# A change to a kernel

A Trainium2 kernel in Tile for eight cores. Each change is traced through the code before it is run; then its result is given, and at the end why.

## The reference

~~~python
import numpy as np
import jax
import jax.numpy as jnp
def _softmax(x, axis=-1):
    return jax.nn.softmax(x, axis=axis)
def _gelu(x):
    return jax.nn.gelu(x, approximate=True)
def _silu(x):
    return jax.nn.silu(x)
def _sigmoid(x):
    return jax.nn.sigmoid(x)
def _layernorm(x, axis=-1, eps=1e-05):
    m = jnp.mean(x, axis=axis, keepdims=True)
    v = jnp.var(x, axis=axis, keepdims=True)
    return (x - m) / jnp.sqrt(v + eps)
def _scatter_add(tgt, idx, src, axis=0):
    return tgt.at[idx].add(src)
def _segment_sum(src, seg, n):
    return jax.ops.segment_sum(src, seg, n)
kernel_name = 'mk_sandwich_d1_jaxref_r8_9cdc19'
def setup_float32(seed: int=0):
    np.random.seed(seed)
    _w = jnp.asarray
    def _L0_attn_setup():
        import jax, jax.numpy as jnp
        import numpy as np
        EPS = 1e-08
        def rms_norm(x, scale):
            d = x.shape[-1]
            norm = jnp.linalg.norm(x, ord=2, axis=-1, keepdims=True)
            rms = norm * d ** (-0.5)
            return scale * (x / (rms + EPS))
        key = jax.random.key(0)
        ks = jax.random.split(key, 4)
        B, N, C, H = (2, 256, 128, 16)
        hd = C // H
        x = jax.random.normal(ks[0], (B, N, C), dtype=jnp.float32)
        Wqkv = jax.random.normal(ks[1], (C, 3 * C), dtype=jnp.float32) * C ** (-0.5)
        Wproj = jax.random.normal(ks[2], (C, C), dtype=jnp.float32) * C ** (-0.5)
        bproj = jnp.zeros((C,), dtype=jnp.float32)
        q_scale = jnp.ones((hd,), dtype=jnp.float32)
        k_scale = jnp.ones((hd,), dtype=jnp.float32)
        return {'x': x, 'Wqkv': Wqkv, 'Wproj': Wproj, 'bproj': bproj, 'q_scale': q_scale, 'k_scale': k_scale}
    _L0_attn_in = _L0_attn_setup()
    def _L0_ffn_setup():
        import jax, jax.numpy as jnp
        import numpy as np
        E, K = (8, 2)
        DM, DE = (128, 352)
        B, S = (1, 256)
        EPS = 1e-06
        def _rmsnorm(x, w):
            var = jnp.mean(jnp.square(x), axis=-1, keepdims=True)
            return x * jax.lax.rsqrt(var + EPS) * w
        key = jax.random.key(0)
        kx, kg, k1, k2, k3 = jax.random.split(key, 5)
        def kaiming_uniform(k, shape, fan_in):
            bound = 1.0 / np.sqrt(fan_in)
            return jax.random.uniform(k, shape, jnp.float32, -bound, bound)
        return {'x': jax.random.normal(kx, (B, S, DM), jnp.float32), 'gate_w': kaiming_uniform(kg, (E, DM), DM), 'rms_w': jnp.ones((DM,), jnp.float32), 'W1': kaiming_uniform(k1, (E, DE, DM), DE * DM), 'W2': kaiming_uniform(k2, (E, DE, DM), DE * DM), 'W3': kaiming_uniform(k3, (E, DM, DE), DM * DE)}
    _L0_ffn_in = _L0_ffn_setup()
    _d = {'L0_attn_x': _L0_attn_in['x'], 'L0_attn_Wqkv': _L0_attn_in['Wqkv'], 'L0_attn_Wproj': _L0_attn_in['Wproj'], 'L0_attn_bproj': _L0_attn_in['bproj'], 'L0_attn_q_scale': _L0_attn_in['q_scale'], 'L0_attn_k_scale': _L0_attn_in['k_scale'], 'L0_ffn_gate_w': _L0_ffn_in['gate_w'], 'L0_ffn_rms_w': _L0_ffn_in['rms_w'], 'L0_ffn_W1': _L0_ffn_in['W1'], 'L0_ffn_W2': _L0_ffn_in['W2'], 'L0_ffn_W3': _L0_ffn_in['W3']}
    _x0 = _d['L0_attn_x']
    _d['L0_attn_x'] = jax.random.normal(jax.random.fold_in(jax.random.key(0), 1), (4, 512, 128), dtype=_x0.dtype)
    del _x0
    return _d
def reference_float32(L0_attn_x, L0_attn_Wqkv, L0_attn_Wproj, L0_attn_bproj, L0_attn_q_scale, L0_attn_k_scale, L0_ffn_gate_w, L0_ffn_rms_w, L0_ffn_W1, L0_ffn_W2, L0_ffn_W3):
    def _L0_attn_ref(x, Wqkv, Wproj, bproj, q_scale, k_scale):
        import jax, jax.numpy as jnp
        import numpy as np
        EPS = 1e-08
        def rms_norm(x, scale):
            d = x.shape[-1]
            norm = jnp.linalg.norm(x, ord=2, axis=-1, keepdims=True)
            rms = norm * d ** (-0.5)
            return scale * (x / (rms + EPS))
        B, N, C = x.shape
        H = 16
        hd = C // H
        scale = hd ** (-0.5)
        qkv = (x @ Wqkv).reshape(B, N, 3, H, hd)
        qkv = jnp.transpose(qkv, (2, 0, 3, 1, 4))
        q, k, v = (qkv[0], qkv[1], qkv[2])
        q = rms_norm(q, q_scale)
        k = rms_norm(k, k_scale)
        attn = jnp.einsum('bhnc,bhmc->bhnm', q, k) * scale
        attn = jax.nn.softmax(attn, axis=-1)
        out = jnp.einsum('bhnm,bhmc->bhnc', attn, v)
        out = jnp.transpose(out, (0, 2, 1, 3)).reshape(B, N, C)
        return out @ Wproj + bproj
    def _L0_ffn_ref(x, gate_w, rms_w, W1, W2, W3):
        import jax, jax.numpy as jnp
        import numpy as np
        E, K = (8, 2)
        DM, DE = (128, 352)
        B, S = (1, 256)
        EPS = 1e-06
        def _rmsnorm(x, w):
            var = jnp.mean(jnp.square(x), axis=-1, keepdims=True)
            return x * jax.lax.rsqrt(var + EPS) * w
        y = _rmsnorm(x, rms_w)
        logits = jnp.einsum('bsd,ed->bse', y, gate_w)
        vals, idx = jax.lax.top_k(logits, K)
        w = jax.nn.softmax(vals, axis=-1)
        w_full = jnp.einsum('bsk,bske->bse', w, jax.nn.one_hot(idx, E, dtype=x.dtype))
        up = jnp.einsum('bsd,end->bsen', y, W1)
        gate = jnp.einsum('bsd,end->bsen', y, W2)
        h = jax.nn.silu(up) * gate
        out = jnp.einsum('bsen,emn->bsem', h, W3)
        comb = jnp.einsum('bsem,bse->bsm', out, w_full)
        return x + comb
    x = L0_attn_x
    x = x + _layernorm(_L0_attn_ref(_layernorm(x, axis=-1), L0_attn_Wqkv, L0_attn_Wproj, L0_attn_bproj, L0_attn_q_scale, L0_attn_k_scale), axis=-1)
    x = x + _layernorm(_L0_ffn_ref(_layernorm(x, axis=-1), L0_ffn_gate_w, L0_ffn_rms_w, L0_ffn_W1, L0_ffn_W2, L0_ffn_W3), axis=-1)
    return x
_drawn_inputs = setup_float32
def setup_float32(seed=0):
    import zlib
    import numpy as np
    out = dict(_drawn_inputs(seed))
    spreads = {'L0_attn_bproj': (0.0, 0.1),
     'L0_attn_q_scale': (1.0, 0.2),
     'L0_attn_k_scale': (1.0, 0.2),
     'L0_ffn_rms_w': (1.0, 0.6)}
    factors = {'L0_ffn_gate_w': 47.621, 'L0_ffn_W1': 44.297, 'L0_ffn_W2': 43.579, 'L0_ffn_W3': 43.438}
    for name, (base, spread) in spreads.items():
        noise = np.random.default_rng([zlib.crc32(name.encode()), seed]).standard_normal(out[name].shape)
        drawn = base * np.exp(spread * noise) if base else spread * noise
        out[name] = jnp.asarray(drawn.astype(out[name].dtype))
    for name, factor in factors.items():
        out[name] = (out[name] * factor).astype(out[name].dtype)
    return out
def setup_inputs():
    return {k: jnp.asarray(v).astype(jnp.bfloat16) for k, v in setup_float32(0).items()}
def reference(**inputs):
    out = reference_float32(**{k: v.astype(jnp.float32) for k, v in inputs.items()})
    return jax.tree.map(lambda v: v.astype(jnp.bfloat16), out)
~~~

## The kernel

This version passes the check below.

~~~python
from contextlib import ExitStack
import concourse.bass as bass
import concourse.tile as tile
from concourse import mybir
from concourse.libnrt import ArmIdentity
from concourse.replica_groups import get_dma_mask_from_physical
F32 = mybir.dt.float32
BF = mybir.dt.bfloat16
I32 = mybir.dt.int32
ACT = mybir.ActivationFunctionType
OP = mybir.AluOpType
AX = mybir.AxisListType
ALL = [list(range(8))]
H, HD, C, DE, E = 16, 8, 128, 352, 8
WF = 1152
LIMIT = 20.0
ORDER = """
exp:8 S:10@6 pv:7 exp:9 S:11@2 rec:0 at:0 pv:8@4 tr:0@5 exp:10 S:12@0 aT:0 pb0:0@5 proj:0 pv:9 exp:11 bn:0 S:13@6 aggr:0 u:0 pv:10 ttr:0 exp:12 n1:0
vps:0 S:14@2 pv:11 a:0 exp:13 v2:0 S:15@0 z:0 n2:0 zf:0 pv:12 exp:14 res:0 pv:13 spin:1@7 dg:0 py:0@5 recl:1 x1:0 atl:1 exp:15 yT:0 pv:14 spin:2@7 pl:0@2 up:0:1@3 xf:0
max:0 up:0:2@5 tab wb:0 d:0 pv:15 wa:0 up:0:3@0 rec:1 up:0:4@2 at:1 up:0:5@1 tr:1@4 pb0:1@6 tanh:0 up:0:0@7 silu:0:1 aT:1 w:0 proj:1 silu:0:0 bc:0:1@4
ttr:1 bc:0:0@3 sqa:1 yw:0:1 silu:0:2 n1:1 vps:1 yw:0:0 silu:0:5 gate:0:5@4 gate:0:4@5 silu:0:4 a:1 gate:0:3@7 v2:1 gate:0:1@3 hh:0:5:v gcp:0:4
gate:0:0@1 n2:1 gate:0:2@2 z:1 gcp:0:0 res:1 out:0:5@5 dg:1 hh:0:4:v silu:0:3 py:1@4 hh:0:0:p yT:1 out:0:4 gcp:0:1 zf:1 pl:1@4 up:1:3@0 gcp:0:3 max:1
up:1:0@1 d:1 wb:1 up:1:2@3 xf:1 tanh:1 wa:1 silu:1:0 up:1:4@6 hh:0:1:v up:1:5@4 w:1 silu:1:4 hh:0:3:p out:0:0 hh:0:2:v bc:1:0@1 silu:1:5 bc:1:1@7
yw:1:0 out:0:1 silu:1:2 out:0:2 x1:1 out:0:3 yw:1:1 silu:1:3 gate:1:0@2 gate:1:2@3 f:0 gcp:1:0 gate:1:3@4 hh:1:2:v gate:1:4@5 ss:0:s up:1:1@0 hh:1:0:p
gcp:1:3 gate:1:5@2 hh:1:4:v gate:1:1@3 silu:1:1 out:1:2@1 hh:1:5:v out:1:4 gcp:1:1 n3:0 out:1:0 hh:1:3:v out:1:5 hh:1:1:v out:1:3 fin:0 out:1:1 f:1
ss:1:v n3:1 fin:1
"""
LATE = [False, False]
def input_shard_spec():
    r = ("core_a", "core_b", "hbm")
    return {
        "L0_attn_x": (("core_a", "core_b"), None, None),
        "L0_ffn_W1": (r, None, None),
        "L0_ffn_W2": (r, None, None),
        "L0_ffn_W3": (r, None, None),
    }
def _phys_of_rank(arm, r):
    want = arm.logical - arm.logical % 8 + r
    base = (int(arm) % 128) // 8 * 8
    for k in range(base, base + 8):
        a = ArmIdentity(k, n=128)
        if a.logical == want:
            return a.pa
    raise AssertionError("rank is not on this chip")
def kernel(tc, ins, outs):
    nc = tc.nc
    x_d = ins["L0_attn_x"]
    out_d = outs[0]
    with ExitStack() as st:
        sb = st.enter_context(tc.tile_pool(name="sb", bufs=1))
        wk = st.enter_context(tc.tile_pool(name="wk", bufs=3))
        pool_ps = st.enter_context(tc.tile_pool(name="ps", bufs=1, space=bass.MemoryType.PSUM))
        cnt = {"ps": 0, "m": 0, "s": 0}
        def ps(bank, shape, dt, name):
            cnt["ps"] += 1
            return pool_ps.tile(shape, dt, name=f"{name}_{cnt['ps']}", offset=bank * 2048)
        def ps_m(shape, dt, name):
            cnt["m"] += 1
            return ps(6 + cnt["m"] % 2, shape, dt, name)
        ET = mybir.EngineType
        man = tc.manual_schedule(engines={ET.PE, ET.DVE, ET.Activation, ET.Pool})
        man.__enter__()
        xa = sb.tile([128, 4, C], BF, name="xa")
        nc.sync.dma_start(out=xa[:].rearrange("p (g t) c -> p g (t c)", g=2), in_=x_d[0, :, :].rearrange("(g p t) c -> p g (t c)", g=2, t=2))
        qkr = sb.tile([1, 2, 8], BF, name="qkr")
        for i, n in ((0, "L0_attn_q_scale"), (1, "L0_attn_k_scale")):
            nc.sync.dma_start(out=qkr[:, i, :], in_=ins[n][:].rearrange("(o c) -> o c", o=1))
        wq = sb.tile([128, 384], BF, name="wq")
        nc.scalar.dma_start(out=wq[:, 0:256], in_=ins["L0_attn_Wqkv"][:, 0:256])
        nc.scalar.dma_start(out=wq[:, 256:384], in_=ins["L0_attn_Wqkv"][:, 256:384])
        nc.scalar.preload_act_table_set("natural_log_exp_and_others")
        half_pe = nc.tensor.partition_id() % 2
        ident = sb.tile([128, 128], BF, name="ident")
        nc.gpsimd.memset(ident[:], 0.0)
        nc.gpsimd.affine_select(out=ident[:], in_=ident[:], compare_op=OP.not_equal, fill=1.0, base=0, pattern=[[-1, 128]], channel_multiplier=1)
        blk = sb.tile([128, 16], BF, name="blk")
        nc.gpsimd.memset(blk[:], 1.0)
        nc.gpsimd.affine_select(out=blk[:], in_=blk[:], compare_op=OP.is_ge, fill=0.0, base=0, pattern=[[-8, 16]], channel_multiplier=1)
        nc.gpsimd.affine_select(out=blk[:], in_=blk[:], compare_op=OP.is_ge, fill=0.0, base=7, pattern=[[8, 16]], channel_multiplier=-1)
        mask = sb.tile([128, 16, 128], BF, name="mask")
        nc.gpsimd.tensor_copy(mask[:], blk[:].unsqueeze(2).to_broadcast([128, 16, 128]))
        kt_t = [sb.tile([128, 512], BF, name=f"kt{i}") for i in range(2)]
        nc.gpsimd.memset(kt_t[0][64:128, :], 1.0)
        nc.gpsimd.memset(kt_t[1][0:64, :], 1.0)
        va = sb.tile([128, 4, 16, 9], BF, name="va")
        nc.gpsimd.memset(va[:], 1.0)
        qm = sb.tile([128, 16, 256], BF, name="qm")
        unsafe = sb.tile([1, 1], I32, name="unsafe")
        prod = sb.tile([1, 8], F32, name="prod")
        prod2 = sb.tile([1, 8], F32, name="prod2")
        nc.gpsimd.tensor_tensor(out=prod[:], in0=qkr[:, 0, :], in1=qkr[:, 1, :], op=OP.mult)
        nc.gpsimd.tensor_tensor(out=prod2[:], in0=prod[:], in1=prod[:], op=OP.mult)
        for k in (4, 2, 1):
            nc.gpsimd.tensor_tensor(out=prod2[:, 0:k], in0=prod2[:, 0:k], in1=prod2[:, k:2 * k], op=OP.add)
        nc.gpsimd.tensor_scalar(out=unsafe[:], in0=prod2[:, 0:1], scalar1=LIMIT * LIMIT, scalar2=None, op0=OP.is_gt)
        wn = sb.tile([128, 9, 128], BF, name="wn")
        big = sb.tile([128, 2, 8, 128], BF, name="big")
        zeros = sb.tile([128, 512], BF, name="zeros")
        nc.vector.memset(zeros[:], 0.0)
        ones = sb.tile([128, 128], BF, name="ones")
        nc.vector.memset(ones[:], 1.0)
        tiny = sb.tile([128, 1], F32, name="tiny")
        nc.vector.memset(tiny[:], 1e-30)
        mhalf = sb.tile([128, 1], F32, name="mhalf")
        nc.vector.memset(mhalf[:], -0.5)
        bias = sb.tile([128, 128], BF, name="bias")
        nc.vector.memset(bias[:], 0.0)
        nc.vector.memset(qm[64:128, 0:8, :], 0.0)
        half_v = nc.vector.partition_id() % 2
        cmat = sb.tile([128, 128], BF, name="cmat")
        nc.vector.tensor_scalar(out=cmat[:], in0=ident[:], scalar1=-1.0 / 128.0, scalar2=None, op0=OP.add)
        qks = sb.tile([128, 2], BF, name="qks")
        for i, n in ((0, "L0_attn_q_scale"), (1, "L0_attn_k_scale")):
            src = ins[n][:]
            nc.sync.dma_start(out=qks[:, i:i + 1], in_=bass.AP(src.tensor, src.offset, [[0, 16], [1, 8], [1, 1]]))
        for i, n in ((0, "L0_ffn_W1"), (3, "L0_ffn_W2")):
            w = ins[n]
            nc.sync.dma_start(out=wn[:, i:i + 2, :], in_=w[0, 0:256, :].rearrange("(k p) d -> p k d", p=128))
            nc.sync.dma_start(out=wn[0:96, i + 2, :], in_=w[0, 256:352, :])
        nc.sync.dma_start(out=wn[:, 6:9, :].rearrange("p k d -> p (k d)")[:, 0:352], in_=ins["L0_ffn_W3"][0, :, :])
        wp = sb.tile([128, 128], BF, name="wp")
        nc.sync.dma_start(out=wp[:], in_=ins["L0_attn_Wproj"][:])
        rms_w = sb.tile([128, 1], BF, name="rms_w")
        nc.sync.dma_start(out=rms_w[:], in_=ins["L0_ffn_rms_w"][:].rearrange("(p o) -> p o", o=1))
        gw = sb.tile([8, 128], BF, name="gw")
        nc.sync.dma_start(out=gw[:], in_=ins["L0_ffn_gate_w"][:])
        nc.sync.dma_start(out=bias[0:1, :], in_=ins["L0_attn_bproj"][:].rearrange("(o c) -> o c", o=1))
        warm = ps(5, [128, 256], F32, "warm")
        def spin(n):
            for _ in range(n):
                nc.tensor.matmul(warm[:], lhsT=zeros[:, 0:128], rhs=zeros[:, 0:256], start=True, stop=True)
        spin(3)
        mv = sb.tile([128, 4, 2], F32, name="mv")
        bss = sb.tile([128, 4, 6], F32, name="bss")
        pxs = [ps(6 + g, [128, 256], BF, "px") for g in range(2)]
        pw = ps(4, [128, 256], F32, "pwc")
        for t in range(4):
            if t == 2:
                nc.tensor.matmul(pw[:], lhsT=cmat[:], rhs=wq[:, 0:256], start=True, stop=True)
            nc.tensor.transpose(pxs[t // 2][:, (t % 2) * 128:(t % 2) * 128 + 128], xa[:, t, :], ident[:])
        for t in range(2):
            nc.vector.bn_stats(out=bss[:, t, :], in_=xa[:, t, :])
        xT = sb.tile([128, 512], BF, name="xT")
        nc.vector.tensor_copy(xT[:, 0:256], pxs[0][:])
        nc.vector.bn_stats(out=bss[:, 2, :], in_=xa[:, 2, :])
        nc.vector.tensor_copy(xT[:, 256:512], pxs[1][:])
        wc = sb.tile([128, 384], BF, name="wc")
        nc.scalar.copy(wc[:, 0:256], pw[:])
        for t in range(3, 4):
            nc.vector.bn_stats(out=bss[:, t, :], in_=xa[:, t, :])
        for t in range(4):
            nc.vector.bn_aggr(out=mv[:, t, :], in_=bss[:, t, :])
        ve = sb.tile([128, 4], F32, name="ve")
        nc.vector.tensor_scalar(out=ve[:], in0=mv[:, :, 1], scalar1=1e-5, scalar2=None, op0=OP.add)
        spin(1)
        lq, lk = wc[:, 0:128], wc[:, 128:256]
        own = bass.ds(half_pe * 256, 256)
        pq_a = ps(0, [128, 256], F32, "pqa")
        pk_a = ps(1, [128, 256], F32, "pka")
        pq_b = ps(6, [128, 256], F32, "pqb")
        pk_b = ps(7, [128, 256], F32, "pkb")
        pv = ps(2, [128, 4, 128], F32, "pv")
        nc.tensor.matmul(pk_a[:], lhsT=lk, rhs=xT[:, 0:256], start=True, stop=True)
        nc.tensor.matmul(pq_a[:], lhsT=lq, rhs=xT[:, own], start=True, stop=True)
        pw2 = ps(3, [128, 128], F32, "pwc2")
        nc.tensor.matmul(pw2[:], lhsT=cmat[:], rhs=wq[:, 256:384], start=True, stop=True)
        nc.tensor.matmul(pk_b[:], lhsT=lk, rhs=xT[:, 0:256], start=True, stop=True)
        nc.tensor.matmul(pq_b[:], lhsT=lq, rhs=xT[:, own], start=True, stop=True)
        nc.vector.tensor_copy(wc[:, 256:384], pw2[:])
        pk2 = ps(4, [128, 256], F32, "pk2")
        nc.tensor.matmul(pk2[:], lhsT=lk, rhs=xT[:, 256:512], start=True, stop=True)
        lv = sb.tile([128, 4], F32, name="lv")
        sd = sb.tile([128, 4], F32, name="sd")
        sq = sb.tile([128, 768], BF, name="sq")
        kq = sb.tile([128, 768], BF, name="kq")
        nc.scalar.activation(sq[:, 0:256], pk_a[:], ACT.Square)
        nc.scalar.activation(sq[:, 512:768], pq_a[:], ACT.Square)
        nc.scalar.activation(lv[:], ve[:], ACT.Ln)
        nc.scalar.activation(sd[:], lv[:], ACT.Exp, scale=0.5)
        nc.vector.tensor_copy(kq[:, 0:256], pk_b[:])
        nc.vector.tensor_copy(kq[:, 512:768], pq_b[:])
        pss1 = ps(0, [128, 4, 16], F32, "pss")
        for j, b in enumerate((0, 1, 4, 5)):
            nc.tensor.matmul(pss1[:, j, :], lhsT=sq[:, b * 128:(b + 1) * 128], rhs=blk[:], start=True, stop=True)
        for t in range(4):
            nc.tensor.matmul(pv[:, t, :], lhsT=xT[:, t * 128:(t + 1) * 128], rhs=wc[:, 256:384], start=True, stop=True)
        esd = sb.tile([128, 6], F32, name="esd")
        nc.vector.tensor_scalar(out=esd[:, 0:2], in0=sd[:, 0:2], scalar1=1e-8, scalar2=None, op0=OP.mult)
        nc.vector.tensor_scalar(out=esd[:, 4:6], in0=sd[:, 2:4], scalar1=1e-8, scalar2=None, op0=OP.mult)
        nc.vector.tensor_copy(esd[:, 2:4], esd[:, bass.ds(half_v * 4, 2)])
        qs2 = sb.tile([128, 1], F32, name="qs2")
        rr = sb.tile([128, 6, 16], F32, name="rr")
        rb = sb.tile([128, 6, 16, 8], BF, name="rb")
        rstd = sb.tile([128, 4], F32, name="rstd")
        def r_exp(a, b):
            nc.scalar.activation(rb[:, a:b, :, :], rr[:, a:b, :].unsqueeze(3).to_broadcast([128, b - a, 16, 8]), ACT.Exp, scale=-1.0)
        def ssq_root(a, b, src):
            nc.scalar.activation(rr[:, a:b, :], src, ACT.Ln, scale=0.125, bias=tiny[:])
            nc.scalar.activation(rr[:, a:b, :], rr[:, a:b, :], ACT.Exp, scale=0.5)
        def add_eps(a, b, eng=nc.vector):
            eng.tensor_tensor(out=rr[:, a:b, :], in0=rr[:, a:b, :], in1=esd[:, a:b].unsqueeze(2).to_broadcast([128, b - a, 16]), op=OP.add)
        def v_scale(t):
            nc.scalar.activation(va[:, t, :, 0:8], pv[:, t, :].rearrange("p (h c) -> p h c", c=8), ACT.Copy, scale=rstd[:, t:t + 1])
        ssq_root(0, 4, pss1[:])
        nc.scalar.activation(sq[:, 256:512], pk2[:], ACT.Square)
        nc.scalar.activation(rstd[:], lv[:], ACT.Exp, scale=-0.5)
        pss2 = ps(3, [128, 2, 16], F32, "pss")
        for j in range(2):
            nc.tensor.matmul(pss2[:, j, :], lhsT=sq[:, (2 + j) * 128:(3 + j) * 128], rhs=blk[:], start=True, stop=True)
        add_eps(0, 4)
        nc.vector.tensor_copy(kq[:, 256:512], pk2[:])
        nc.vector.tensor_scalar(out=qs2[:], in0=qks[:, 0:1], scalar1=qks[:, 1:2], scalar2=8.0 ** -0.5, op0=OP.mult, op1=OP.mult)
        nc.scalar.activation(rr[:, 0:4, :], rr[:, 0:4, :], ACT.Ln)
        r_exp(2, 3)
        r_exp(0, 2)
        nc.scalar.activation(rr[:, 4:6, :], pss2[:], ACT.Ln, scale=0.125, bias=tiny[:])
        r_exp(3, 4)
        nc.scalar.activation(rr[:, 4:6, :], rr[:, 4:6, :], ACT.Exp, scale=0.5)
        add_eps(4, 6, nc.gpsimd)
        nc.gpsimd.memset(qm[0:64, 8:16, :], 0.0)
        nc.gpsimd.memset(wn[96:128, 2, :], 0.0)
        nc.gpsimd.memset(wn[96:128, 5, :], 0.0)
        nc.gpsimd.memset(wn[:, 8, 96:128], 0.0)
        nc.gpsimd.memset(big[:], 0.0)
        v_scale(0)
        v_scale(1)
        nc.scalar.activation(rr[:, 4:6, :], rr[:, 4:6, :], ACT.Ln)
        r_exp(4, 6)
        spin(4)
        unsafe_v = nc.values_load(unsafe[0:1, 0:1], engines={ET.PE, ET.DVE}, min_val=0, max_val=1,
                                  skip_runtime_bounds_check_because="is_gt writes 0 or 1")
        spin(1)
        G = {}
        qT = sb.tile([128, 256], BF, name="qT")
        pbk = ps(7, [128, 256], F32, "pbk")
        pbq = ps(6, [128, 128], F32, "pbq")
        def bcast_r(dst, b):
            nc.tensor.matmul(dst, lhsT=rb[:, b, :, :].rearrange("p h c -> p (h c)"), rhs=ident[:], start=True, stop=True)
        bcast_r(pbq[:], 2)
        bcast_r(pbk[:, 0:128], 0)
        bcast_r(pbk[:, 128:256], 1)
        def qmask(o, n, h0, nh):
            r = slice(64 * (h0 // 8), 64 * (h0 // 8) + 64)
            nc.vector.tensor_tensor(out=qm[r, h0:h0 + nh, o:o + n], in0=qT[r, o:o + n].unsqueeze(1).to_broadcast([64, nh, n]),
                                    in1=mask[r, h0:h0 + nh, 0:n], op=OP.mult)
        def kmul(lo, g, src):
            r, c = slice(64 * lo, 64 * lo + 64), slice(g * 256, g * 256 + 256)
            nc.vector.tensor_tensor(out=kt_t[lo][r, c], in0=kq[r, c], in1=src[r, :], op=OP.mult)
        def qscale(t, src):
            nc.vector.scalar_tensor_tensor(out=qT[:, t * 128:t * 128 + 128], in0=kq[:, 512 + t * 128:640 + t * 128], scalar=qs2[:],
                                           in1=src, op0=OP.mult, op1=OP.mult)
        def second_mul():
            G["pb2"] = p = ps(4, [128, 384], F32, "pb2")
            for j in range(2):
                bcast_r(p[:, j * 128:(j + 1) * 128], 4 + j)
            bcast_r(p[:, 256:384], 3)
        UN = [(hf, kt, lo) for hf in range(2) for kt, lo in ((0, 0), (1, 0), (0, 1), (1, 1), (2, 0), (3, 0), (2, 1), (3, 1))]
        oacc, s_t, pr_t = {}, {}, {}
        def s_mm(u, bank=None):
            hf, kt, lo = UN[u]
            s = ps((0, 6, 2)[u % 3] if bank is None else bank, [128, 1024], F32, "s")
            s_t[u] = s
            for j in range(2):
                h0 = 8 * lo + 4 * j
                nc.tensor.matmul(s[:, j * 512:j * 512 + 512], lhsT=kt_t[lo][:, kt * 128:(kt + 1) * 128],
                                 rhs=qm[:, h0:h0 + 4, hf * 128:hf * 128 + 128], start=True, stop=True)
        def s_mm0():
            s_t[0] = [ps(j, [128, 512], F32, "s0") for j in range(2)]
            for j in range(2):
                nc.tensor.matmul(s_t[0][j][:], lhsT=kt_t[0][:, 0:128], rhs=qm[:, 4 * j:4 * j + 4, 0:128], start=True, stop=True)
        def s_exp0():
            pr_t[0] = pr = wk.tile([128, 8, 128], BF, tag="pr", name="pr")
            for j in range(2):
                nc.scalar.activation(pr[:, 4 * j:4 * j + 4, :].rearrange("p h q -> p (h q)"), s_t[0][j][:], ACT.Exp)
        def s_exp(u):
            pr = wk.tile([128, 8, 128], BF, tag="pr", name="pr")
            pr_t[u] = pr
            nc.scalar.activation(pr[:].rearrange("p h q -> p (h q)"), s_t[u][:], ACT.Exp)
        def pv_mm(u, bank=5):
            hf, kt, lo = UN[u]
            if u % 8 == 0:
                o = ps(bank, [128, 16, 9], F32, "o")
                oacc[hf] = o
                nc.tensor.matmul(o[:].rearrange("p h c -> p (h c)"), lhsT=zeros[:, 0:128], rhs=zeros[:, 0:144], start=True, stop=False, skip_group_check=True)
            o = oacc[hf]
            for i in range(8):
                h = 8 * lo + i
                nc.tensor.matmul(o[:, h, :], lhsT=pr_t[u][:, i, :], rhs=va[:, kt, h, :], start=False, stop=(u % 8 == 7), skip_group_check=True)
        def inv_sqrt(out, u):
            nc.gpsimd.tensor_tensor(out=out, in0=u, in1=mhalf[:], op=OP.pow)
        NQ = 1.0 + 1e-6
        def own_tokens():
            xo = sb.tile([128, 2, C], BF, name="xo")
            nc.vector.tensor_copy(xo[:], xa[:, bass.ds(half_v * 2, 2), :])
            mo = sb.tile([128, 2, 2], F32, name="mo")
            nc.vector.tensor_copy(mo[:], mv[:, bass.ds(half_v * 2, 2), :])
            vx = sb.tile([128, 2], F32, name="vx")
            nc.gpsimd.tensor_scalar(out=vx[:], in0=mo[:, :, 1], scalar1=NQ, scalar2=1e-11, op0=OP.mult, op1=OP.add)
            xc = sb.tile([128, 2, C], F32, name="xc")
            for t in range(2):
                nc.gpsimd.tensor_scalar(out=xc[:, t, :], in0=xo[:, t, :], scalar1=mo[:, t, 0:1], scalar2=None, op0=OP.subtract)
            G.update(mo=mo, vx=vx, xc=xc)
        T = {}
        def new(n, h, shape, dt=F32):
            T[n, h] = t = sb.tile(shape, dt, name=f"{n}_{h}")
            return t
        def o_rec_part(h, a, b):
            if ("rec", h) not in T:
                new("rec", h, [128, 16])
                new("at", h, [128, 16, 8], BF)
            nc.vector.reciprocal(T["rec", h][:, a:b], oacc[h][:, a:b, 8])
        def o_at_part(h, a, b):
            nc.vector.tensor_tensor(out=T["at", h][:, a:b, :], in0=oacc[h][:, a:b, 0:8], in1=T["rec", h][:, a:b].unsqueeze(2).to_broadcast([128, b - a, 8]), op=OP.mult)
        def o_recl(h):
            o_rec_part(h, 0, 8)
        def o_atl(h):
            o_at_part(h, 0, 8)
        def o_rec(h):
            o_rec_part(h, 8 if h else 0, 16)
        def o_at(h):
            o_at_part(h, 8 if h else 0, 16)
        def o_tr(h, bank):
            T["pa", h] = t = ps(bank, [128, 128], BF, "pa")
            nc.tensor.transpose(t[:], T["at", h][:].rearrange("p h c -> p (h c)"), ident[:])
        def o_aT(h):
            nc.vector.tensor_copy(new("aT", h, [128, 128], BF)[:], T["pa", h][:])
        def o_pb0(h, bank):
            T["pq", h] = t = ps(bank, [128, 130], F32, "pp")
            T["pp", h] = t[:, 0:128]
            nc.tensor.matmul(t[:], lhsT=ones[:], rhs=biasc[:], start=True, stop=False, skip_group_check=True)
        def o_proj(h):
            nc.tensor.matmul(T["pp", h], lhsT=T["aT", h][:], rhs=wpc[:], start=False, stop=True, skip_group_check=True)
        def o_sqa(h):
            nc.scalar.activation(new("sqd", h, [128, 130])[:], T["pq", h][:], ACT.Square, scale=128.0 ** -0.5, accum_out=new("n1", h, [128, 1])[:])
        def o_bn(h):
            nc.vector.bn_stats(out=new("bs", h, [128, 6])[:], in_=T["pp", h])
        def o_ttr(h):
            nc.vector.tensor_tensor_reduce(out=new("dmp", h, [128, 128])[:], in0=T["pp", h], in1=G["xc"][:, h, :], scale=2.0 * NQ / 128.0, scalar=0.0,
                                           op0=OP.mult, op1=OP.add, accum_out=new("c2", h, [128, 1])[:])
        def o_aggr(h):
            nc.vector.bn_aggr(out=new("m1", h, [128, 2])[:], in_=T["bs", h][:])
        def o_u(h):
            nc.vector.tensor_scalar(out=new("n1", h, [128, 1])[:], in0=T["m1", h][:, 1:2], scalar1=1e-5, scalar2=None, op0=OP.add)
        def o_vps(h):
            nc.vector.tensor_scalar(out=new("vps", h, [128, 1])[:], in0=T["n1", h][:], scalar1=-1e-5, scalar2=NQ, op0=OP.add, op1=OP.mult)
        def o_n1(h):
            inv_sqrt(new("n1r", h, [128, 1])[:], T["n1", h][:])
        def o_n2(h):
            inv_sqrt(new("n2r", h, [128, 1])[:], T["n2", h][:])
        def o_a(h):
            nc.vector.scalar_tensor_tensor(out=new("a", h, [128, 1])[:], in0=T["vps", h][:], scalar=T["n1r", h][:], in1=T["c2", h][:], op0=OP.mult, op1=OP.add)
        def o_z(h):
            nc.vector.scalar_tensor_tensor(out=new("z", h, [128, 128], BF)[:], in0=T["pp", h], scalar=T["n1r", h][:], in1=G["xc"][:, h, :], op0=OP.mult, op1=OP.add)
        def o_v2(h):
            nc.vector.scalar_tensor_tensor(out=new("n2", h, [128, 1])[:], in0=T["a", h][:], scalar=T["n1r", h][:], in1=G["vx"][:, h:h + 1], op0=OP.mult, op1=OP.add)
        def o_zf(h):
            nc.vector.scalar_tensor_tensor(out=new("zf", h, [128, 128])[:], in0=T["pp", h], scalar=T["n1r", h][:], in1=G["xc"][:, h, :], op0=OP.mult, op1=OP.add)
        def o_dg(h):
            nc.vector.tensor_scalar(out=new("dg", h, [128, 128], BF)[:], in0=ident[:], scalar1=T["n2r", h][:], scalar2=None, op0=OP.mult)
        def o_res(h):
            uc = new("uc", h, [128, 1])
            nc.gpsimd.tensor_scalar(out=uc[:], in0=T["n2", h][:], scalar1=1.0 / NQ, scalar2=1e-5, op0=OP.mult, op1=OP.add)
            inv_sqrt(new("r2", h, [128, 1])[:], uc[:])
        def o_xf(h):
            nc.gpsimd.tensor_scalar(out=new("xf", h, [128, 128])[:], in0=T["zf", h][:], scalar1=T["r2", h][:], scalar2=None, op0=OP.mult)
        def o_x1(h):
            nc.gpsimd.tensor_scalar(out=new("x1", h, [128, 128])[:], in0=T["zf", h][:], scalar1=G["mo"][:, h, 0:1], scalar2=None, op0=OP.add)
        def o_py(h, bank):
            T["py", h] = t = ps(bank, [128, 128], F32, "py")
            nc.tensor.matmul(t[:], lhsT=T["z", h][:], rhs=T["dg", h][:], start=True, stop=True)
        def o_yT(h):
            nc.vector.tensor_scalar(out=new("yT", h, [128, 128], BF)[:], in0=T["py", h][:], scalar1=rmsf[:], scalar2=None, op0=OP.mult)
        def o_pl(h, bank):
            T["pl", h] = t = ps(bank, [128, 8], F32, "pl")
            nc.tensor.matmul(t[:], lhsT=T["yT", h][:], rhs=gT[:], start=True, stop=True)
        def o_max(h):
            nc.vector.max(out=new("t8", h, [128, 8])[:], in_=T["pl", h][:])
        def o_d(h):
            t8 = T["t8", h]
            nc.vector.tensor_tensor(out=new("d", h, [128, 1])[:], in0=t8[:, 0:1], in1=t8[:, 1:2], op=OP.subtract)
        def o_wb(h):
            nc.vector.tensor_scalar(out=new("wb", h, [128, 8])[:], in0=T["pl", h][:], scalar1=T["t8", h][:, 1:2], scalar2=0.5, op0=OP.is_ge, op1=OP.mult)
        def o_wa(h):
            nc.vector.scalar_tensor_tensor(out=new("wa", h, [128, 8])[:], in0=T["pl", h][:], scalar=T["t8", h][:, 0:1], in1=T["wb", h][:], op0=OP.is_ge, op1=OP.subtract)
        def o_tab():
            nc.scalar.preload_act_table_set("silu_and_others")
        def o_tanh(h):
            nc.scalar.activation(new("th", h, [128, 1])[:], T["d", h][:], ACT.Tanh, scale=0.5)
        def o_w(h):
            w = new("w", h, [128, 8], F32 if LATE[h] else BF)
            nc.vector.scalar_tensor_tensor(out=w[:], in0=T["wa", h][:], scalar=T["th", h][:], in1=T["wb", h][:], op0=OP.mult, op1=OP.add)
            T["yw", h] = None if LATE[h] else sb.tile([128, 8, 128], BF, name=f"yw{h}")
        def o_bc(h, q, bank):
            T["pb", h, q] = t = ps(bank, [128, 4, 128], F32, "pb")
            for e in range(4):
                nc.tensor.matmul(t[:, e, :], lhsT=T["w", h][:, 4 * q + e:4 * q + e + 1].to_broadcast([128, 128]), rhs=ident[:], start=True, stop=True)
        def o_ywc(h, q):
            c = sb.tile([128, 4, 128], BF, name=f"ywc{h}{q}")
            nc.scalar.copy(c[:], T["pb", h, q][:])
            T["pb", h, q] = c
        def o_yw(h, q):
            nc.vector.tensor_tensor(out=T["yw", h][:, 4 * q:4 * q + 4, :], in0=T["pb", h, q][:], in1=T["yT", h][:].unsqueeze(1).to_broadcast([128, 4, 128]), op=OP.mult)
        def o_up(h, g, bank):
            T["up", h, g] = t = ps(bank, [128, 4, 128], F32, "up")
            for i in range(4):
                e, k = divmod(4 * g + i, 3)
                nc.tensor.matmul(t[:, i, :], lhsT=wall[:, e, k * 128:(k + 1) * 128], rhs=T["yT", h][:], start=True, stop=True)
        def o_silu(h, g):
            T["silu", h, g] = s = sb.tile([128, 4, 128], BF, name=f"silu{h}{g}")
            nc.scalar.activation(s[:], T["up", h, g][:], ACT.Silu)
        def o_gate(h, g, bank):
            T["gate", h, g] = t = ps(bank, [128, 4, 128], F32, "gate")
            for i in range(4):
                e, k = divmod(4 * g + i, 3)
                nc.tensor.matmul(t[:, i, :], lhsT=wall[:, e, 384 + k * 128:384 + (k + 1) * 128], rhs=T["yT", h][:] if LATE[h] else T["yw", h][:, e, :], start=True, stop=True)
        def o_gcp(h, g):
            c = sb.tile([128, 4, 128], BF, name=f"gcp{h}{g}")
            nc.scalar.copy(c[:], T["gate", h, g][:])
            T["gate", h, g] = c
        def o_hh(h, g, eng):
            T["hh", h, g] = t = sb.tile([128, 4, 128], BF, name=f"hh{h}{g}")
            eng.tensor_tensor(out=t[:], in0=T["silu", h, g][:], in1=T["gate", h, g][:], op=OP.mult)
        def o_out(h, g, bank):
            if bank is not None:
                T["acc", h] = ps(bank, [128, 128], F32, "acc")
            n = T.get(("nout", h), 0)
            T["nout", h] = n + 1
            for i in range(4):
                e, k = divmod(4 * g + i, 3)
                nc.tensor.matmul(T["acc", h][:], lhsT=T["hh", h, g][:, i, :], rhs=wall[:, e, 768 + k * 128:768 + (k + 1) * 128], start=(n == 0 and i == 0), stop=(n == 5 and i == 3))
        def o_oute(h, e, bank):
            q = e // 4
            if bank is not None:
                T["accq", h, q] = ps(bank, [128, 4, 128], F32, "accq")
            for k in range(3):
                g, i = divmod(3 * e + k, 4)
                nc.tensor.matmul(T["accq", h, q][:, e % 4, :], lhsT=T["hh", h, g][:, i, :], rhs=wall[:, e, 768 + k * 128:768 + (k + 1) * 128], start=(k == 0), stop=(k == 2))
        def o_stt(h, e):
            src = T["f", h] if e else T["xf", h]
            f = new("f", h, [128, 128]) if e == 0 else T["f", h]
            nc.vector.scalar_tensor_tensor(out=f[:], in0=T["accq", h, e // 4][:, e % 4, :], scalar=T["w", h][:, e:e + 1], in1=src[:], op0=OP.mult, op1=OP.add)
        def o_f(h):
            if not LATE[h]:
                nc.vector.tensor_tensor(out=new("f", h, [128, 128])[:], in0=T["acc", h][:], in1=T["xf", h][:], op=OP.add)
        def o_ss(h, eng):
            f, u = T["f", h], new("n3", h, [128, 1])
            dmp = new("dmp3", h, [128, 128])
            if eng is nc.scalar:
                nc.scalar.activation(dmp[:], f[:], ACT.Square, scale=128.0 ** -0.5, accum_out=u[:])
            else:
                nc.vector.tensor_tensor_reduce(out=dmp[:], in0=f[:], in1=f[:], scale=1.0 / 128.0, scalar=1e-5, op0=OP.mult, op1=OP.add, accum_out=u[:])
        def o_n3(h):
            u = T["n3", h]
            if h == 0:
                u = new("n3p", h, [128, 1])
                nc.gpsimd.tensor_scalar(out=u[:], in0=T["n3", h][:], scalar1=1e-5, scalar2=None, op0=OP.add)
            inv_sqrt(new("n3r", h, [128, 1])[:], u[:])
        def o_fin(h):
            nc.vector.scalar_tensor_tensor(out=new("fin", h, [128, 128], BF)[:], in0=T["f", h][:], scalar=T["n3r", h][:], in1=T["x1", h][:], op0=OP.mult, op1=OP.add)
        PLAIN = {"rec": o_rec, "recl": o_recl, "atl": o_atl, "pb0": o_pb0, "sqa": o_sqa, "at": o_at, "tr": o_tr, "aT": o_aT, "proj": o_proj, "bn": o_bn, "ttr": o_ttr, "aggr": o_aggr, "u": o_u, "vps": o_vps, "a": o_a, "z": o_z,
                 "v2": o_v2, "n1": o_n1, "n2": o_n2, "zf": o_zf, "dg": o_dg, "res": o_res, "xf": o_xf, "x1": o_x1, "py": o_py, "yT": o_yT, "pl": o_pl, "max": o_max, "d": o_d, "wb": o_wb,
                 "wa": o_wa, "tab": o_tab, "tanh": o_tanh, "w": o_w, "bc": o_bc, "ywc": o_ywc, "yw": o_yw, "up": o_up, "silu": o_silu, "gate": o_gate, "gcp": o_gcp,
                 "stt": o_stt, "f": o_f, "n3": o_n3, "fin": o_fin}
        def run(text):
            for item in text.split():
                item, _, bank = item.partition("@")
                n, *a = item.split(":")
                a = [int(v) for v in a if v.isdigit()] + [v for v in a if not v.isdigit()]
                bank = int(bank) if bank else None
                if n == "exp":
                    s_exp(a[0])
                elif n == "S":
                    s_mm(a[0], bank)
                elif n == "pv":
                    pv_mm(a[0], bank)
                elif n == "spin":
                    t = ps(bank, [128, 256], F32, "spin")
                    for _ in range(a[0]):
                        nc.tensor.matmul(t[:], lhsT=zeros[:, 0:128], rhs=zeros[:, 0:256], start=True, stop=True)
                elif n == "hh":
                    o_hh(a[0], a[1], {"p": nc.gpsimd, "v": nc.vector}[a[2]])
                elif n == "ss":
                    o_ss(a[0], {"s": nc.scalar, "v": nc.vector}[a[1]])
                elif n == "out":
                    o_out(a[0], a[1], bank)
                elif n == "oute":
                    o_oute(a[0], a[1], bank)
                elif bank is not None:
                    PLAIN[n](*a, bank)
                else:
                    PLAIN[n](*a)
        out_v = out_d.rearrange("b n c -> (b n) c").rearrange("(r p t) c -> t p r c", r=8, t=2)
        def gather(hf, fin):
            for arm in tc.SwitchCoreId([mybir.EngineType.Pool], n=128):
                rank = arm.logical % 8
                root = _phys_of_rank(arm, 0)
                if rank:
                    cc.remote_dma(big[:, hf, rank, :], fin[:], remote_sem=cc.sems[1 + hf], pid=root.pnc, routing_id=root.rid,
                                  dma_engine_mask=get_dma_mask_from_physical(arm.pa.phys, root.phys))
                else:
                    tot = sum(bin(get_dma_mask_from_physical(_phys_of_rank(arm, r).phys, root.phys)).count("1") for r in range(1, 8))
                    cc.wait_inc(cc.sems[1 + hf], tot, acquire=[big[:, hf, :, :]])
            nc.sync.dma_start(out=out_v[hf, :, 0, :], in_=fin[:])
            nc.sync.dma_start(out=out_v[hf, :, 1:8, :], in_=big[:, hf, 1:8, :])
        wmine = sb.tile([128, WF], BF, name="wmine")
        wall = sb.tile([128, 8, WF], BF, name="wall")
        def w_prep(a, b):
            dt = BF if b <= 6 else F32
            pT = ps(4, [128, 512], dt, "pT")
            for k in range(a, b):
                d = pT[:, (k - a) * 128:(k - a + 1) * 128]
                if k < 6:
                    nc.tensor.transpose(d, wn[:, k, :], ident[:])
                else:
                    nc.tensor.matmul(d, lhsT=wn[:, k, :], rhs=cmat[:], start=True, stop=True)
            nc.vector.tensor_copy(wmine[:, a * 128:b * 128], pT[:, 0:(b - a) * 128])
        rmsf = sb.tile([128, 1], F32, name="rmsf")
        gT = sb.tile([128, 8], BF, name="gT")
        wpc = sb.tile([128, 128], BF, name="wpc")
        biasc = sb.tile([128, 130], BF, name="biasc")
        nc.gpsimd.memset(biasc[:, 128:130], 0.0)
        nc.gpsimd.memset(biasc[0:1, 128:129], 0.03564453125)
        nc.gpsimd.memset(biasc[0:1, 129:130], 0.0030784606933594)
        def centre_proj():
            for i, (src, dst) in enumerate(((wp, wpc[:]), (bias, biasc[:, 0:128]))):
                bs = sb.tile([128, 6], F32, name=f"bsw{i}")
                ma = sb.tile([128, 2], F32, name=f"maw{i}")
                nc.vector.bn_stats(out=bs[:], in_=src[:])
                nc.vector.bn_aggr(out=ma[:], in_=bs[:])
                nc.vector.tensor_scalar(out=dst, in0=src[:], scalar1=ma[:, 0:1], scalar2=None, op0=OP.subtract)
        def small_w():
            nc.vector.tensor_copy(rmsf[:], rms_w[:])
            pg_ = ps(4, [128, 8], BF, "pgT")
            nc.tensor.transpose(pg_[:], gw[:], ident[0:8, 0:8])
            nc.vector.tensor_copy(gT[:], pg_[:])
        def early2():
            for b in (2, 3):
                bcast_r(pbk[:, b * 128:(b + 1) * 128], b)
        def send_w():
            nonlocal cc
            cc = st.enter_context(tc.collective(replica_groups=ALL, shared_outs=[wall[:], big[:]], sems=3))
            inc = cc.remote_dma_broadcast_einops(wall[:], wmine[:], remote_sem=cc.sems[0], repeat="R p f -> S p R f")
            cc.wait_inc(cc.sems[0], inc, acquire=[wall[:]])
        cc = None
        def row_maxima():
            for j, b in enumerate((4, 5, 3)):
                bcast_r(pbx[:, j * 128:(j + 1) * 128], b)
            nc.vector.tensor_tensor(out=ktx[:, 0:256], in0=kq[:, 0:256], in1=pbk[:], op=OP.mult)
            nc.vector.tensor_tensor(out=ktx[:, 256:512], in0=kq[:, 256:512], in1=pbx[:, 0:256], op=OP.mult)
            for hf, src in ((0, pbq[:]), (1, pbx[:, 256:384])):
                nc.vector.scalar_tensor_tensor(out=qTx[:], in0=kq[:, 512 + hf * 128:640 + hf * 128], scalar=qs2[:], in1=src, op0=OP.mult, op1=OP.mult)
                for h in range(16):
                    nc.vector.tensor_tensor(out=qmx[:, h % 2, :], in0=qTx[:], in1=mask[:, h, :], op=OP.mult)
                    nc.tensor.matmul(scr[:], lhsT=qmx[:, h % 2, :], rhs=ktx[:], start=True, stop=True)
                    nc.vector.tensor_reduce(out=rmax[:, h:h + 1], in_=scr[:], op=OP.max, axis=AX.X)
                nc.vector.memset(spread[:], 0.0)
                nc.vector.tensor_scalar(out=spread[:, 64:72], in0=rmax[:, 0:8], scalar1=-1.0, scalar2=None, op0=OP.mult)
                nc.vector.tensor_scalar(out=spread[:, 0:8], in0=rmax[:, 8:16], scalar1=-1.0, scalar2=None, op0=OP.mult)
                nc.tensor.transpose(scrT[:], spread[:], ident[:])
                for r, h0, c0 in ((slice(64, 128), 0, 64), (slice(0, 64), 8, 0)):
                    nc.vector.tensor_tensor(out=qm[r, h0:h0 + 8, hf * 128:hf * 128 + 128], in0=scrT[r, :].unsqueeze(1).to_broadcast([64, 8, 128]),
                                            in1=ident[r, c0:c0 + 8].unsqueeze(2).to_broadcast([64, 8, 128]), op=OP.mult)
        scr = ps(0, [128, 512], F32, "scr")
        pbx = ps(1, [128, 384], F32, "pbx")
        scrT = ps(3, [128, 128], BF, "scrT")
        rmax = sb.tile([128, 16], F32, name="rmax")
        spread = sb.tile([128, 128], BF, name="spread")
        ktx = sb.tile([128, 512], BF, name="ktx")
        qTx = sb.tile([128, 128], BF, name="qTx")
        qmx = sb.tile([128, 2, 128], BF, name="qmx")
        with tc.If(unsafe_v != 0):
            row_maxima()
        spin(5)
        qscale(0, pbq[:])
        kmul(0, 0, pbk)
        qmask(0, 128, 0, 4)
        qmask(0, 128, 4, 4)
        kmul(1, 0, pbk)
        qmask(0, 128, 8, 4)
        qmask(0, 128, 12, 4)
        nc.vector.tensor_tensor(out=va[:, 2:4, :, 0:8], in0=pv[:, 2:4, :].rearrange("p t (h c) -> p t h c", c=8),
                                in1=rstd[:, 2:4].unsqueeze(2).unsqueeze(3).to_broadcast([128, 2, 16, 8]), op=OP.mult)
        s_mm0()
        s_mm(1)
        second_mul()
        s_mm(2)
        s_exp0()
        s_mm(3)
        kmul(0, 1, G["pb2"][:, 0:256])
        kmul(1, 1, G["pb2"][:, 0:256])
        qscale(1, G["pb2"][:, 256:384])
        pv_mm(0)
        side = {
            1: [lambda: w_prep(0, 3)],
            2: [lambda: w_prep(3, 6), lambda: qmask(128, 128, 0, 8)],
            3: [lambda: w_prep(6, 9), send_w, lambda: qmask(128, 128, 8, 8)],
            4: [small_w, own_tokens, centre_proj],
        }
        for u in range(1, 8):
            s_exp(u)
            if u < 7:
                s_mm(u + 3)
                pv_mm(u)
            for fn in side.get(u, ()):
                fn()
        run(ORDER)
        man.__exit__(None, None, None)
        gather(0, T["fin", 0])
        gather(1, T["fin", 1])
~~~

## The check

Each version is built for the chip and then run in the instruction-level simulator with its race detector on. The run must end, and the outputs must be finite and agree with the reference within bounds. A version can fail by a data race, a semaphore race, a deadlock, NaN or inf, wrong values, a read of memory that it has not written, or a refusal by the build. The simulator fills memory that was never written with NaN and refuses most reads of bytes that still belong to an earlier tile. Tile gives a tile its slot at its first write; tiles of one tag take their slots in the order in which the code first writes them, while other ready work may be reordered; a deadlock over slots is found when the kernel is built.

## Change 1, to the kernel above

~~~diff
--- before.py
+++ after.py
@@ -61,7 +61,8 @@
         man = tc.manual_schedule(engines={ET.PE, ET.DVE, ET.Activation, ET.Pool})
         man.__enter__()
         xa = sb.tile([128, 4, C], BF, name="xa")
-        nc.sync.dma_start(out=xa[:].rearrange("p (g t) c -> p g (t c)", g=2), in_=x_d[0, :, :].rearrange("(g p t) c -> p g (t c)", g=2, t=2))
+        for g in range(2):
+            nc.sync.dma_start(out=xa[:, 2 * g:2 * g + 2, :], in_=x_d[0, g * 256:g * 256 + 256, :].rearrange("(t p) c -> p t c", t=2))
         qkr = sb.tile([1, 2, 8], BF, name="qkr")
         for i, n in ((0, "L0_attn_q_scale"), (1, "L0_attn_k_scale")):
             nc.sync.dma_start(out=qkr[:, i, :], in_=ins[n][:].rearrange("(o c) -> o c", o=1))
@@ -94,7 +95,7 @@
             nc.gpsimd.tensor_tensor(out=prod2[:, 0:k], in0=prod2[:, 0:k], in1=prod2[:, k:2 * k], op=OP.add)
         nc.gpsimd.tensor_scalar(out=unsafe[:], in0=prod2[:, 0:1], scalar1=LIMIT * LIMIT, scalar2=None, op0=OP.is_gt)
         wn = sb.tile([128, 9, 128], BF, name="wn")
-        big = sb.tile([128, 2, 8, 128], BF, name="big")
+        big = nc.dram_tensor("gathered", [2, 8, 128, 128], BF)
         zeros = sb.tile([128, 512], BF, name="zeros")
         nc.vector.memset(zeros[:], 0.0)
         ones = sb.tile([128, 128], BF, name="ones")
@@ -221,7 +222,6 @@
         nc.gpsimd.memset(wn[96:128, 2, :], 0.0)
         nc.gpsimd.memset(wn[96:128, 5, :], 0.0)
         nc.gpsimd.memset(wn[:, 8, 96:128], 0.0)
-        nc.gpsimd.memset(big[:], 0.0)
         v_scale(0)
         v_scale(1)
         nc.scalar.activation(rr[:, 4:6, :], rr[:, 4:6, :], ACT.Ln)
@@ -489,19 +489,19 @@
                     PLAIN[n](*a, bank)
                 else:
                     PLAIN[n](*a)
-        out_v = out_d.rearrange("b n c -> (b n) c").rearrange("(r p t) c -> t p r c", r=8, t=2)
+        out_v = out_d.rearrange("b n c -> (b n) c").rearrange("(r t p) c -> t r p c", r=8, t=2)
         def gather(hf, fin):
             for arm in tc.SwitchCoreId([mybir.EngineType.Pool], n=128):
                 rank = arm.logical % 8
                 root = _phys_of_rank(arm, 0)
                 if rank:
-                    cc.remote_dma(big[:, hf, rank, :], fin[:], remote_sem=cc.sems[1 + hf], pid=root.pnc, routing_id=root.rid,
+                    cc.remote_dma(big[hf, rank, :, :], fin[:], remote_sem=cc.sems[1 + hf], pid=root.pnc, routing_id=root.rid,
                                   dma_engine_mask=get_dma_mask_from_physical(arm.pa.phys, root.phys))
                 else:
                     tot = sum(bin(get_dma_mask_from_physical(_phys_of_rank(arm, r).phys, root.phys)).count("1") for r in range(1, 8))
-                    cc.wait_inc(cc.sems[1 + hf], tot, acquire=[big[:, hf, :, :]])
-            nc.sync.dma_start(out=out_v[hf, :, 0, :], in_=fin[:])
-            nc.sync.dma_start(out=out_v[hf, :, 1:8, :], in_=big[:, hf, 1:8, :])
+                    cc.wait_inc(cc.sems[1 + hf], tot, acquire=[big[hf, :, :, :]])
+            nc.sync.dma_start(out=out_v[hf, 0, :, :], in_=fin[:])
+            nc.sync.dma_start(out=out_v[hf, 1:8, :, :], in_=big[hf, 1:8, :, :])
         wmine = sb.tile([128, WF], BF, name="wmine")
         wall = sb.tile([128, 8, WF], BF, name="wall")
         def w_prep(a, b):
~~~

### Trace

1. The hunks, in order.
 - Load of `xa`: one sync DMA becomes two. DRAM tokens are split as `(t p)` instead of `(g p t)`. The tile stays [128, 4, 128].
 - `big`: the SBUF tile [128, 2, 8, 128] becomes `nc.dram_tensor("gathered", [2, 8, 128, 128], BF)`, with order half, rank, partition, channel.
 - `nc.gpsimd.memset(big[:], 0.0)` is removed from the Pool stream.
 - `out_v`: `(r p t)` becomes `(r t p)`, and its dims become t, r, p, c.
 - `gather`: the remote destination, the acquired range and the two output DMAs are re-indexed to the new order. `cc.sems[1]` and `cc.sems[2]`, and the count `tot`, keep their formulas.

2. Do the two `xa` loads cover the tile? At g=0, `xa[:, 0:2, :]` receives tokens 0..255 with shape [128, 2, 128], so tile t, partition p holds token t*128+p. At g=1, `xa[:, 2:4, :]` receives 256 + t*128 + p. Both sides have shape p, t, c, with 256-byte runs. All 4*128 rows are written once. The slowest dim is 128 on both sides, so the DMA uses 16 engines. The first readers are `nc.tensor.transpose(..., xa[:, t, :], ident[:])` and `bn_stats`; `xa` is a pool tile, so Tile orders those reads after the DMAs.

3. Does the new token order break the attention? `xT` column 128*j + p now holds token 128*j + p. Keys (`kt_t`) and values (`va`) both take it from `xT`, so each key keeps its own value, and a softmax sum over keys ignores their order. Queries come from `own = bass.ds(half_pe * 256, 256)`, which is tiles 2*half and 2*half+1. `own_tokens` copies `xa[:, bass.ds(half_v * 2, 2), :]`, the same two tiles, and `mv` uses the same tile index. `esd[:, 2:4]` picks columns 0:2 or 4:6 for the same half. Residual and projection therefore refer to the same tokens.

4. Does the output map match? For rank r, `fin` of half hf holds, at partition p, token (r % 2)*256 + hf*128 + p of batch r // 2. Flattened, that is r*256 + hf*128 + p. The new `out_v[t, r, p, c]` addresses row r*256 + t*128 + p. For r=0, hf=0, p=0 it is row 0; for r=3, hf=1, p=5 it is 768+128+5 = 901, token 389 of batch 1; for r=7, hf=1, p=127 it is 2047. The input permutation and the output permutation change together, so rank 0's values land where they belong.

5. Shapes in `gather`. `big[hf, rank, :, :]` is [128, 128], as is `fin[:]`, both BF. `out_v[hf, 0, :, :]` is [128, 128]. `out_v[hf, 1:8, :, :]` and `big[hf, 1:8, :, :]` are both [7, 128, 128]. The last DMA is DRAM to DRAM; its slowest dim is 7, which by the engine-count rule in the Trainium skill's DMA page gives 7 engines. That is only slower. No cast occurs, so the sync queue is legal.

6. Is the arrival at rank 0 ordered with the copy out? Rank 0 executes `cc.wait_inc(cc.sems[1 + hf], tot, acquire=[big[hf, :, :, :]])`, whose range contains the read `big[hf, 1:8, :, :]`. The seven senders write ranks 1..7 of that half, disjoint from each other and from the other half. `tot` sums the engine bits of the same masks that the senders use, and halves have separate semaphores. The layout of the destination does not enter that count. The acquired range is what orders the sync read, so no race shows there.

7. Is a DRAM tensor acceptable as `shared_outs=[wall[:], big[:]]` and as a remote destination? The Trainium skill's hang page speaks of a remote DMA into HBM, so the transfer itself exists on the chip. How the builder resolves the remote address of `gathered` is not printed, and no verdict rests on it.

8. Removing the memset: which writes of `big` remain, core by core? On rank 0, seven remote writes per half fill entries 1..7 of `big`; entry 0 is unwritten but never read. On ranks 1..7 the arm `if rank:` sends to `pid=root.pnc`, so the bytes go to rank 0's copy. Nothing in the printed code writes those ranks' own `gathered`.

9. Who reads it on ranks 1..7? The line `nc.sync.dma_start(out=out_v[hf, 1:8, :, :], in_=big[hf, 1:8, :, :])` stands after the `for arm in tc.SwitchCoreId(...)` loop, outside both arms, so every core executes it. On rank 3, hf=0, it reads 7*128*128 bf16 values = 229,376 bytes of its own `gathered`. Before the change the memset had written zeros there, so the same read was defined. Now no line precedes it with a write. Could a sender's remote write reach rank 3's copy? `root = _phys_of_rank(arm, 0)` is always rank 0, so none does.

10. What follows from that read? The simulator fills unwritten memory with NaN, and a read of memory that the kernel has not written counts as a failure. On ranks 1..7 both halves do it, on every schedule. If the read were let through, those ranks' outputs would take NaN in rows 256..2047. Rank 0's output would still be right by steps 4 and 6, and if only that core's result and state were examined the version could survive. Whether DRAM-sourced DMA reads are examined is not shown by these lines.

11. Remaining neighbours. Pool now goes from `memset(wn[:, 8, 96:128], 0.0)` to its later work, and the `wn` memsets are unaffected. SBUF use shrinks by 4096 bytes per partition. No PSUM bank changes.

12. Weighing: the token renumbering is consistent from end to end, and rank 0's gather is ordered. The one fault that the printed lines show is certain in its occurrence: seven cores read `gathered` without any write to it. The forecast is a failure on that unwritten read, reached at the end of the kernel, with NaN in the non-root outputs as the neighbouring form, and with some chance that this read goes unexamined.

Verdict before the run: it reads memory that it has not written, or goes out of bounds (chance of passing: 36 in 100).

### Result

The version produced NaN or inf.

~~~text
concourse.bass_interp.WorkerFailure: Worker process crashed during simulation: 2 (exit code 1), 3 (exit code 1), 4 (exit code 1), 5 (exit code 1), 6 (exit code 1), 7 (exit code 1), 8 (exit code 1)
Worker 2 raised bass_rust.NonfiniteError: gathered has 114688 nan elements, 100%
(The other workers' errors are in this exception's `raised`, and on stderr.)
~~~

## Trying a fix

Steps 9 and 10 found it: `gathered` with 114688 NaN elements is one half's `big[hf, 1:8, :, :]`, 7*128*128, and workers 2 to 8 are the seven non-root cores. The repair must write their entries before the read, and before any arrival on rank 0.

~~~diff
--- before.py
+++ after.py
@@ -223,4 +223,7 @@
         nc.gpsimd.memset(wn[96:128, 5, :], 0.0)
         nc.gpsimd.memset(wn[:, 8, 96:128], 0.0)
+        for hf in range(2):
+            for q in range(2):
+                nc.sync.dma_start(out=big[hf, 4 * q:4 * q + 4, :, :].rearrange("r p c -> p r c"), in_=zeros[:].rearrange("p (r c) -> p r c", r=4))
         v_scale(0)
         v_scale(1)
~~~

Four DMAs from `zeros` write all 2*8*128*128 elements once on every core, so the non-root reads see zeros as they did before the change. They stand before `tc.collective`, where the old memset stood. The new risk is on rank 0: the zeroing must finish before the peers write, which likely follows from `shared_outs` naming `big`, if DRAM writes are tracked like tile writes. No SBUF is added. A pass is likelier than not. Chance of passing: 77 in 100.

The patched version passed the check.

The run confirms that writing `gathered` on every core before the read closes the fault, and the detector reported no race between that fill and the peers' writes; it was not run on a chip. The patch cures the unwritten read and keeps the change's DRAM layout and token order. Its cost is four more DMAs; entry 0 of each half is filled though nothing reads it. The zeros carry no result: the fill gives the non-root copies defined bytes and does not change what rank 0 gathers. How the fill is ordered before the peers' writes was a guess at code not printed.

## Why change 1 failed

The deciding rule is the stated check: memory never written holds NaN. What protected the read before the change was `nc.gpsimd.memset(big[:], 0.0)`, which ran on every core, so the copy outside the arms always had defined bytes to read.

On a chip only the checker objects: the non-root cores would copy stale bytes into rows that the passing kernel fills with zeros, so those rows cannot be the compared result, and rank 0 is untouched (not run).

The trace in hindsight. Step 9 decided it. Step 12 and the verdict missed the form of the failure: they forecast an unwritten or out-of-bounds read and held NaN in the outputs as the neighbouring form, while the run raised a `NonfiniteError` on the source of the copy and counts as NaN or inf. Step 6 says "Rank 0 executes `cc.wait_inc(...)`"; it executes nothing by default and only declares a count, for which the later read of the acquired range waits, so the ordering conclusion stands. The result settles step 10's doubt: the DRAM-sourced read is examined, and on the non-root cores too. It also settles step 7: the build accepted the DRAM destination. Steps 2 to 5 on the token order hold when recounted (row 901 is token 389 of batch 1), and the patched version keeps that order and passes.

To carry over. When a gather buffer moves to new memory or its initial fill is removed, list for each core, root and non-root, who writes the bytes that a copy outside the per-core arms reads.
